# A change to a kernel

A Trainium2 kernel in raw Bass. Each change is traced through the code before it is run; then its result is given, and at the end why.

## The inputs

From the reference program:

~~~python
kernel_name = 'mk_metaformer_d2_conv_nchw2048_r4_70dbf0'
~~~

The reference program's inputs, by name, type and shape:

~~~text
x: float32 [4, 512, 16, 16]
L0_conv_w1: float32 [64, 512]
L0_conv_b1: float32 [64]
L0_conv_w2: float32 [64, 512]
L0_conv_b2: float32 [64]
L0_conv_w3: float32 [512, 512]
L0_conv_b3: float32 [512]
L0_conv_alpha: float32 [1]
L0_ffn_ln_weight: float32 [512]
L0_ffn_router_weight: float32 [512, 16]
L0_ffn_gate_up_proj: float32 [16, 512, 2048]
L0_ffn_down_proj: float32 [16, 1024, 512]
L0_ffn_shared_gate_w: float32 [512, 1024]
L0_ffn_shared_up_w: float32 [512, 1024]
L0_ffn_shared_down_w: float32 [1024, 512]
L1_conv_W: float32 [512, 512, 9, 1]
L1_conv_b: float32 [512]
L1_ffn_w1: float32 [1408, 512]
L1_ffn_w2: float32 [1408, 512]
L1_ffn_w3: float32 [512, 1408]
~~~

## The kernel

This version passes the check below. Parts that the changes do not touch are left out, as marked.

~~~python
from contextlib import ExitStack
import numpy as np
import concourse.bass as bass
from concourse import mybir
from concourse.alu_op_type import AluOpType as ALU
FP32 = mybir.dt.float32
BF16 = mybir.dt.bfloat16
U32 = mybir.dt.uint32
F16 = mybir.dt.float16
F8 = mybir.dt.float8e4
ACT = mybir.ActivationFunctionType
AX = mybir.AxisListType
P = 128
BATCH, C, IMH, IMW = 4, 512, 16, 16
SP = IMH * IMW
TOK = BATCH * SP
NT = TOK // P
KC = C // P
D = 64
EXPERTS, TOPK = 16, 4
FF = 1024
CAP = 320
MAX_ROUNDS = -(-TOK // CAP)
ROUND_SLOTS = EXPERTS * CAP
SLOTS = MAX_ROUNDS * ROUND_SLOTS
UNIT_COLS = -(-CAP // P)
SLOT_COLS = (MAX_ROUNDS * EXPERTS + 1) * UNIT_COLS
# ... lines 28 to 33 left out
GROUP = 4
ABS_PARTS = 4
ABS_TILES = 4
FH = FF // P
PIECE = 2048
PIECES = 6
RING = 3
HALF = TOK // 2
DOWN_K = 4
LOW_SCALE = 256.0
W_SCALE = 64.0
BACK_RING = 8
Z_RING = 4
# ... lines 47 to 55 left out
def rsqrt(nc, link, out, v, scale, eps, scratch):
    V, n = nc.vector, out.shape[-1]
# ... lines 58 to 60 left out
    link(V.tensor_scalar(out.bitcast(U32), t.bitcast(U32), -1.0, RSQRT_SEED, ALU.mult, ALU.add))
    for _ in range(3):
        link(V.tensor_tensor(t, out, out, ALU.mult))
# ... lines 64 to 69 stand in the diff
THIRD = CAP - 2 * P
def tiles_of(n):
    return [min(P, n - j * P) for j in range(-(-n // P))]
def attention_and_experts(nc, io, keep):
    ctx = ExitStack()
    with ctx:
        def sb(name, shape, dt=FP32):
            return ctx.enter_context(nc.sbuf_tensor(name, shape, dt))
        def bank(name):
            return ctx.enter_context(nc.psum_tensor(name, [P, 512], FP32))
        def sem(name):
            return ctx.enter_context(nc.semaphore(name))
        x_tm, ident, inv_ws, ternary = keep["x_tm"], keep["ident"], keep["inv_ws"], keep["ternary"]
        conv_hi, conv_lo = keep["conv_hi"], keep["conv_lo"]
        bias_hi, bias_lo = keep["bias_hi"], keep["bias_lo"]
# ... lines 85 to 95 left out
        conv = between[:, :, :]
        bias = x16[0:1, 0:2, :].rearrange("p a n -> p (a n)").bitcast(FP32)
        rows = sb("rows", [P, NT, C])
        got = rows
        abs_w = rows[:, GROUP:GROUP + 2, :].rearrange("p t c -> p (t c)").bitcast(BF16)
        chunks = sb("chunks", [P, CHUNK_RING, CHUNK])
# ... lines 102 to 105 left out
        early = sb("early", [P, 2 * xn_size + w3_size + small])
        xn_tm = early[:, 0:xn_size].rearrange("p (t c) -> p t c", c=C)
        xn_cm = early[:, xn_size:2 * xn_size].rearrange("p (k n) -> p k n", k=KC)
        at = 2 * xn_size
# ... lines 110 to 114 left out
        part = early[:, at + C:at + 2 * C]
        at += 2 * C
        e12 = early[0:D, at:at + 4 * SP].rearrange("p (n j s) -> p n j s", n=2, j=2)
# ... lines 118 to 124 stand in the diff
        at += NT * TOPK * P // 2
        h_hi = early[:, at:at + FH * HALF // 2].bitcast(F16).rearrange("p (m n) -> p m n", m=FH)
# ... lines 127 to 134 stand in the diff
            return early[:, first:first + NT * EXPERTS].rearrange("p (t e) -> p t e", e=EXPERTS)
        one = NT * EXPERTS
# ... lines 137 to 140 left out
        logits, elog, mask, before = [per_expert(first + i * one) for i in range(4)]
# ... lines 142 to 145 left out
        router = sb("router", [P, KC, EXPERTS])
# ... lines 147 to 155 left out
        zn_cm = sb("zn_cm", [P, 2, KC, P])
# ... lines 157 to 164 left out
        base = sb("base", [P, EXPERTS])
# ... lines 166 to 177 left out
        slots = sb("slots", [P, NT, TOPK], U32)
        rounds = sb("rounds", [P, 1], U32)
# ... lines 180 to 190 stand in the diff
        ps = bank("ps")
# ... lines 192 to 198 stand in the diff
        chunk_in = [sem(f"chunk_in{j}") for j in range(CHUNK_RING)]
        abs_ready = sem("abs_ready")
# ... lines 201 to 204 left out
        signed = sem("signed")
# ... lines 206 to 213 left out
        e_ready = sem("e_ready")
        scored = sem("scored")
        max_ready = sem("max_ready")
        prob_ready = sem("prob_ready")
# ... lines 218 to 222 left out
        x1_ready = sem("x1_ready")
        zn_ready = sem("zn_ready")
        zn_turned = sem("zn_turned")
        zn_cm_ready = sem("zn_cm_ready")
# ... lines 227 to 233 left out
        hi_ready = sem("hi_ready")
        split_ready = sem("split_ready")
# ... lines 236 to 245 stand in the diff
        x_hi_ready = sem("x_hi_ready")
        x_lo_ready = sem("x_lo_ready")
# ... lines 248 to 257 left out
        y_free = sem("y_free")
        got_in = [sem(f"got_in{j}") for j in range(BACK_RING)]
        added = sem("added")
        conv_in = sem("conv_in")
        conv_hi_ready = sem("conv_hi_ready")
        block = ctx.enter_context(nc.Block())
        FIRST, REST = range(GROUP), range(GROUP, NT)
        ROUTED = tiles_of(CAP)
# ... lines 266 to 277 stand in the diff
            return eng.value_load(rounds[0:1, 0:1], min_val=1, max_val=MAX_ROUNDS)
        def chunk_of(c):
# ... lines 280 to 285 stand in the diff
                slot = j % RING
                sp.wait_ge(split_ready, U * (2 * PIECES) + (2 * j + 2))
                for dst, src in sources:
                    sp.dma_start(dst, src).then_inc(raw_in[slot], 16)
            def pieces(U, gate, up, down, first, last):
                for j in range(first, last):
                    if j < 4:
                        load(U, j, gate_up_piece(raw[j % RING], j, gate, up))
                    else:
                        v = down_view(raw[j % RING])
                        k = (j - 4) * DOWN_K
# ... lines 297 to 309 stand in the diff
            for n in range(BATCH):
                sp.dma_start(x_cm[:, :, n * SP:(n + 1) * SP],
                             io["x"][n].rearrange("(k p) h w -> p k (h w)", p=P)).then_inc(x_in[n], 16)
            sp.wait_ge(w_in, 9 * 16)
            for c in range(3):
# ... lines 315 to 333 stand in the diff
                    gu = io["gate_up"][bass.ds(e, 1), :, :].rearrange("o (k p) f -> p (o k) f", p=P)
                    dn = io["down"][bass.ds(e, 1), :, :].rearrange("o (k p) c -> p (o k) c", p=P)
                    U = r * EXPERTS + e + 1
                    sources = (gu[:, :, 0:FF], gu[:, :, FF:2 * FF], dn)
                    pieces(U, *sources, 0, 2)
                    sp.wait_ge(gu_summed, U * FH)
                    sp.nop(nofuse=True)
                    sp.wait_ge(rows_in, U * (16 * len(ROUTED)))
# ... lines 342 to 353 left out
        def _(pool):
# ... lines 355 to 357 left out
            pool.affine_select(out=ident[:, :], in_=ident[:, :], compare_op=ALU.not_equal, fill=1.0,
                               base=0, pattern=[[-1, P]], channel_multiplier=1).then_inc(const_ready, 1)
            pool.affine_select(out=upper[:, :], in_=ones[:, :], compare_op=ALU.is_gt, fill=0.0,
                               base=0, pattern=[[1, P]], channel_multiplier=-1).then_inc(const_ready, 1)
            pool.iota(expert_ids[:, :], pattern=[[1, EXPERTS]], base=0, channel_multiplier=0,
                      allow_small_or_imprecise_dtypes=True).then_inc(const_ready, 1)
            pool.iota(base[:, :], pattern=[[CAP, EXPERTS]], base=0, channel_multiplier=0,
# ... lines 365 to 371 stand in the diff
            nc.gpsimd.partition_all_reduce(abs_all[:, :], abs_sum[:, :], P, bass.bass_isa.ReduceOp.add).then_inc(abs_summed, 1)
            def gather(u):
                pool.wait_ge(turned_in, u * (16 * len(ROUTED)))
                pool.nop(nofuse=True)
                nc.gpsimd.tensor_copy(slot_ids[:, :], lists[:, bass.ds(u * UNIT_COLS, UNIT_COLS)]).then_inc(ids_ready, 1)
# ... lines 377 to 382 left out
            def store(u):
# ... lines 384 to 390 left out
                pool.sem_inc(y_free, 1)
            def bring_back(source):
                for i in range(NT * TOPK):
                    k, t = divmod(i, NT)
                    if i >= BACK_RING:
                        pool.wait_ge(added, i - BACK_RING + 1)
# ... lines 397 to 411 stand in the diff
                store(u)
            pool.wait_ge(rows_in, n * (EXPERTS * 48) + 48)
# ... lines 414 to 419 left out
        def _(act):
            S = nc.scalar
            act.dma_start(w12[:, :, 0:D], io["w1t"].rearrange("(k p) m -> p k m", p=P)).then_inc(w_in, 16)
# ... lines 423 to 437 left out
            def relu(n):
# ... lines 439 to 441 left out
                for j in range(2):
                    S.activation(e12[:, n % 2, j, :], pe_[j * D:(j + 1) * D, 0:SP], ACT.Relu,
                                 bias=b12[:, j:j + 1]).then_inc(e_ready, 1)
            def exp(s):
                act.wait_ge(max_ready, s + 1)
                if s >= 2:
                    act.wait_ge(prob_turned, s - 1)
                S.activation(prob[:, s % 2, :], ps[:, 0:SP], ACT.Exp,
                             bias=nmax[:, s:s + 1], accum_out=psum_row[:, s:s + 1]).then_inc(prob_ready, 1)
            def turned_copy(s):
                act.wait_ge(prob_turned, s + 1)
                if s >= 2:
                    act.wait_ge(mixed, s - 1)
                S.copy(prob_t[:, s % 2, :], pt[:, 0:SP]).then_inc(prob_t_ready, 1)
            def sum_abs(c):
                i, part, k, count, width = chunk_of(c)
                act.wait_ge(chunk_in[c % CHUNK_RING], 16 * (c // CHUNK_RING + 1))
                if c:
                    act.wait_ge(abs_ready, c)
                S.activation(abs_w[:, 0:width], chunks[:, c % CHUNK_RING, 0:width], ACT.Abs,
                             accum_out=abs_part[:, i, part:part + 1]).then_inc(abs_ready, 1)
            def make_ternary(j):
                c = len(CHUNKS) + j
                i, part, k, count, width = chunk_of(c)
# ... lines 466 to 472 stand in the diff
                             saturate=False).then_inc(signed, 1)
            def zn_copy(t):
                act.wait_ge(zn_turned, t + 1)
                if t >= 2:
                    act.wait_ge(routed, t - 1)
                S.copy(zn_cm[:, t % 2, :, :],
                       zn_bank(t)[:, :].rearrange("p (k m) -> p k m", k=KC)).then_inc(zn_cm_ready, 1)
            def x_high(t):
                act.wait_ge(zn_turned, t + 1)
                S.copy(x_hi[:, :, t * P:(t + 1) * P],
                       zn_bank(t)[:, :].rearrange("p (k m) -> p k m", k=KC)).then_inc(x_hi_ready, 1)
            def hi(U, j, part):
                act.wait_ge(raw_in[j % RING], (U * (PIECES // RING) + j // RING) * 32 + 32)
                if j == 0:
                    act.wait_ge(gu_summed, U * FH)
                elif j == 1:
                    act.wait_ge(half_summed, U)
                elif j == 2:
                    act.wait_ge(y_summed, U)
                else:
                    act.wait_ge(gu_summed, U * FH + 2 * (j - 2))
                c = slice(part * PIECE // 2, (part + 1) * PIECE // 2)
                S.mul(w_hi[:, j % RING, c], raw[j % RING][:, c], W_SCALE).then_inc(hi_ready, 1)
            def silu(U, m, n):
                act.wait_ge(gu_summed, U * FH + m + 1)
                S.activation(gated[:, m % 2, 0:n], gate_ps[m % 2][:, 0:n], ACT.Silu, scale=1.0 / W_SCALE).then_inc(silu_ready, 1)
            def hidden_high(U, m, n):
                act.wait_ge(hid_ready, U * FH + m + 1 + 2)
                S.copy(h_hi[:, m, 0:n], hid[:, m % 2, 0:n]).then_inc(h_hi_ready, 1)
            def take(u):
                act.wait_ge(y_summed, u + 2)
                act.wait_ge(y_free, u + 1)
                for j in range(2):
                    S.mul(y_sb[:, j, :], y_ps[j][:, :], 1.0 / W_SCALE)
                S.copy(y_sb[0:THIRD, 2, :], y_ps[3][0:THIRD, :]).then_inc(y_taken, 1)
            def take_third(u):
# ... lines 509 to 517 stand in the diff
                    hidden_high(U, m, n)
                    if m + AHEAD < len(HALVES):
# ... lines 520 to 532 left out
            exp(2)
            sum_abs(2)
# ... lines 535 to 631 stand in the diff
                for j, half in HALVES[0:2]:
                    hi(u + 2, j, half)
# ... lines 634 to 640 left out
        def _(pe):
            T = nc.tensor
# ... lines 643 to 689 left out
            def mix(s):
                pe.wait_ge(prob_t_ready, s + 1)
                if s >= 2:
                    pe.wait_ge(x1_ready, s - 1)
                else:
                    pe.wait_ge(xn_cm_ready, NT)
                for j in range(2):
                    mm = T.matmul(pb[s % 2][:, :], prob_t[:, s % 2, j * P:(j + 1) * P],
                                  xn_tm[:, s // 2 * 2 + j, :], start=(j == 0), stop=(j == 1))
# ... lines 699 to 711 stand in the diff
                    mm = T.transpose(zn_bank(t)[:, k * P:(k + 1) * P], zn(t)[:, k * P:(k + 1) * P], ident[:, :])
# ... lines 713 to 722 stand in the diff
                pe.wait_ge(mask_ready, 1)
                T.matmul(ps[:, 0:P], upper[:, :], mask[:, :, :].rearrange("p t e -> p (t e)"), start=True, stop=True)
                T.matmul(ps[:, P:2 * P], ones[:, :], mask[:, :, :].rearrange("p t e -> p (t e)"),
                         start=True, stop=True).then_inc(counted, 1)
# ... lines 727 to 730 left out
            def add_third(m, hi_w, lo_w):
                c = slice(2 * P, CAP)
                for o in range(KC):
                    oc = slice(o * P, (o + 1) * P)
                    mm = three(third_ps[:, o, :], hi_w[:, m % DOWN_K, oc], lo_w[:, m % DOWN_K, oc], h_hi[:, m, c], h_lo[:, m, c],
                               m == 0 and o == 0, m == FH - 1, skip_group_check=True)
                return mm
# ... lines 738 to 743 stand in the diff
            def gate_up(U, m, g, n):
                j, i = divmod(m, 2)
                if i == 0 and g == 0:
                    pe.wait_ge(split_ready, U * (2 * PIECES) + 2 * (j + 1 + RING))
                if g == 0:
                    pe.wait_ge(hid_ready, U * FH + m + 1)
# ... lines 750 to 756 left out
            def down(U, tiles, d, first_unit=False, last_unit=False):
# ... lines 758 to 772 left out
                if d == 1 and last_unit:
                    steps = [(k, i) for i in range(len(tiles)) for k in range(DOWN_K)]
                    pe.wait_ge(h_ready, U * FH + FH)
                for k, i in steps:
                    m, w = d * DOWN_K + k, tiles[i]
                    c = slice(i * P, i * P + w)
                    if i == 0 and not (d == 1 and last_unit):
                        pe.wait_ge(h_ready, U * FH + m + 1)
                    mm = three(y_ps[i][0:w, :], h_hi[:, m, c], h_lo[:, m, c], hi_w[:, k, :], lo_w[:, k, :],
                               m == 0, m == FH - 1)
                    if wide and d == 0 and i == 1:
# ... lines 784 to 789 stand in the diff
                    if wide:
                        pe.wait_ge(third_ready, U)
                        pe.nop(nofuse=True)
                        for o in range(KC):
# ... lines 794 to 799 stand in the diff
                for d in range(2):
                    down(U, tiles, d, last_unit=last_unit)
# ... lines 802 to 806 left out
            for s in range(NT):
                if s + 1 < NT:
                    score(s + 1)
# ... lines 810 to 817 stand in the diff
                if s == 0:
                    for t in REST:
                        turn_xn(t)
# ... lines 821 to 826 stand in the diff
            mix(NT - 1)
            route(2)
            route(3)
            pe.wait_ge(x_lo_ready, GROUP)
            pe.wait_ge(x1_ready, NT - 1)
# ... lines 832 to 863 stand in the diff
                with pe.Else():
                    unit(u + 1, ROUTED)
            last = n * EXPERTS + 1
            pe.wait_ge(turned_in, n * (EXPERTS * 16 * len(ROUTED)) + 16 * len(SHARED))
            unit(last, SHARED, last_unit=True)
        @block.vector
        def _(dve):
            steps = [0]
            def step(ins):
                steps[0] += 1
                ins.then_inc(dve_step, 1)
            def settle():
                dve.wait_ge(dve_step, steps[0])
            def link(ins):
                step(ins)
                settle()
# ... lines 880 to 904 left out
            def add_attention(s):
# ... lines 906 to 909 left out
                V.scalar_tensor_tensor(x_tm[:, s, :], pb[s % 2][:, :], gain[:, s:s + 1], x_tm[:, s, :],
                                       ALU.mult, ALU.add).then_inc(x1_ready, 1)
                dve.wait_ge(x1_ready, s + 1)
                step(V.bn_stats(stats[:, s, :], x_tm[:, s, :]))
            def token_scales(tiles):
                t0, t1 = tiles[0], tiles[-1] + 1
                settle()
                for t in tiles:
                    step(V.bn_aggr(mv1[:, t, :], stats[:, t, :]))
                settle()
# ... lines 920 to 925 stand in the diff
                        weigh(tiles[i - 1], steps[0] - 1)
                weigh(tiles[-1], steps[0])
            def weigh(t, made):
                dve.wait_ge(dve_step, made)
                V.tensor_tensor(zn(t), zn(t), lnw[:, :], ALU.mult).then_inc(zn_ready, 1)
            def x_low(t):
                dve.wait_ge(x_hi_ready, t + 1)
                V.tensor_tensor(x_lo[:, :, t * P:(t + 1) * P], zn_bank(t)[:, :].rearrange("p (k m) -> p k m", k=KC),
                                x_hi[:, :, t * P:(t + 1) * P], ALU.subtract).then_inc(x_lo_ready, 1)
            def lo(U, j, part):
                dve.wait_ge(hi_ready, U * (2 * PIECES) + (2 * j + part + 1))
                c = slice(part * PIECE // 2, (part + 1) * PIECE // 2)
                V.scalar_tensor_tensor(w_lo[:, j % RING, c], raw[j % RING][:, c], W_SCALE, w_hi[:, j % RING, c],
                                       ALU.mult, ALU.subtract).then_inc(split_ready, 1)
            def hidden(U, m, n):
                dve.wait_ge(silu_ready, U * FH + m + 1)
                V.scalar_tensor_tensor(hid[:, m % 2, 0:n], up_ps[m % 2][:, 0:n], 1.0 / W_SCALE, gated[:, m % 2, 0:n],
                                       ALU.mult, ALU.mult).then_inc(hid_ready, 1)
            def hidden_low(U, m, n):
                dve.wait_ge(h_hi_ready, U * FH + m + 1)
                V.tensor_tensor(h_lo[:, m, 0:n], hid[:, m % 2, 0:n], h_hi[:, m, 0:n],
# ... lines 947 to 957 stand in the diff
                for t in range(NT):
                    step(V.max_index(top_at[:, t, :], top[:, t, :], logits[:, t, :]))
                best = top[:, :, 0:1]
                V.tensor_tensor(elog[:, :, :], logits[:, :, :], best.to_broadcast([P, NT, EXPERTS]), ALU.subtract).then_inc(shifted_ready, 1)
                V.tensor_tensor(etop[:, :, :], top[:, :, 0:TOPK], best.to_broadcast([P, NT, TOPK]), ALU.subtract).then_inc(shifted_ready, 1)
# ... lines 963 to 974 left out
            def affinities():
                dve.wait_ge(elog_ready, 2)
                link(V.tensor_reduce(esum[:, :], elog[:, :, :], AX.X, ALU.add))
                link(V.reciprocal(resum[:, :], esum[:, :]))
                step(V.tensor_tensor(aff[:, :, :], etop[:, :, :],
                                     resum[:, :].rearrange("p (t o) -> p t o", o=1).to_broadcast([P, NT, TOPK]), ALU.mult))
            def number():
# ... lines 982 to 995 left out
            def place():
# ... lines 997 to 1013 left out
            def find_places():
                flat = slots[:, :, :].rearrange("p t k -> p (t k)")
                link(V.tensor_copy(at_f[:, 0, :], flat))
                link(V.tensor_scalar(at_f[:, 1, :], at_f[:, 0, :], 1.0 / CAP, 0.5 / CAP - 0.5, ALU.mult, ALU.add))
                link(V.tensor_scalar(at_f[:, 1, :], at_f[:, 1, :], ROUND, None, ALU.add))
                link(V.tensor_scalar(at_f[:, 1, :], at_f[:, 1, :], -ROUND, None, ALU.add))
                link(V.scalar_tensor_tensor(at_f[:, 0, :], at_f[:, 1, :], float(UNIT_COLS * P - CAP), at_f[:, 0, :],
                                            ALU.mult, ALU.add))
                link(V.tensor_copy(at_int[:, 1, :], at_f[:, 0, :]))
# ... lines 1023 to 1032 stand in the diff
                dve.wait_ge(y_summed, 1)
                for t in range(len(SHARED)):
                    last = V.scalar_tensor_tensor(x_tm[:, t, :], y_ps[t][:, :], 1.0 / W_SCALE, x_tm[:, t, :], ALU.mult, ALU.add)
# ... lines 1036 to 1055 left out
            dve.sem_inc(hid_ready, 2)
# ... lines 1057 to 1062 left out
            row_max(1)
            add_assembly(0)
            row_max(2)
# ... lines 1066 to 1076 stand in the diff
            lo(0, 0, 0)
            add_assembly(3)
            add_attention(2)
            row_max(5)
# ... lines 1081 to 1154 stand in the diff
            with dve.Fori(0, n * EXPERTS) as u:
                unit(u + 1, CAP, lambda m: None)
# ... lines 1157 to 1162 left out
            dve.wait_ge(added, NT * TOPK)
# ... lines 1164 to 1176 left out
def scan(nc, io, keep):
    ctx = ExitStack()
    with ctx:
        def sb(name, shape, dt=FP32):
            return ctx.enter_context(nc.sbuf_tensor(name, shape, dt))
        def bank(name):
            return ctx.enter_context(nc.psum_tensor(name, [P, 512], FP32))
        def sem(name):
            return ctx.enter_context(nc.semaphore(name))
        x_tm, ident, state = keep["x_tm"], keep["ident"], keep["state"]
        conv_hi, conv_lo = keep["conv_hi"], keep["conv_lo"]
        bias_hi, bias_lo = keep["bias_hi"], keep["bias_lo"]
# ... lines 1189 to 1221 left out
        def _(act):
            S = nc.scalar
# ... lines 1224 to 1237 left out
        def _(pe):
            T = nc.tensor
# ... lines 1240 to 1281 left out
        def _(dve):
# ... lines 1283 to 1290 left out
            def chunks(new, g):
# ... lines 1292 to 1300 left out
            def one(s, new, parity):
                def add(g, out):
# ... lines 1303 to 1323 left out
def ternary_ffn(nc, io, keep):
    ctx = ExitStack()
    with ctx:
        def sb(name, shape, dt=FP32):
            return ctx.enter_context(nc.sbuf_tensor(name, shape, dt))
        def bank(name):
            return ctx.enter_context(nc.psum_tensor(name, [P, 512], FP32))
        def sem(name):
            return ctx.enter_context(nc.semaphore(name))
# ... lines 1333 to 1342 left out
        silu = sb("silu", [P, 2, 512])
# ... lines 1344 to 1393 left out
        def half(ps, n=512):
# ... lines 1395 to 1414 left out
        def _(act):
            S = nc.scalar
# ... lines 1417 to 1483 left out
        def _(pe):
            T = nc.tensor
            for t in range(NT):
                ps = (x_ps, y_ps)[t % 2]
# ... lines 1488 to 1561 left out
        def _(dve):
            V = nc.vector
            done = [0]
            def link(ins):
                done[0] += 1
                ins.then_inc(dve_step, 1)
                dve.wait_ge(dve_step, done[0])
            def step(ins):
                done[0] += 1
                ins.then_inc(dve_step, 1)
# ... lines 1572 to 1660 left out
        def sb(name, shape, dt=FP32):
            return ctx.enter_context(nc.sbuf_tensor(name, shape, dt))
# ... lines 1663 to 1667 left out
            "conv_hi": sb("conv_hi", [P, KC, C], F16),
            "conv_lo": sb("conv_lo", [P, KC, C], F16),
            "bias_hi": sb("bias_hi", [1, C], F16),
            "bias_lo": sb("bias_lo", [1, C], F16),
# ... lines 1672 to 1678 left out
def kernel(**inputs):
# ... lines 1680 to 1694 left out
    io = {k: nc.dram_tensor(f"in_{k}", v.shape, FP32, kind="ExternalInput").ap() for k, v in host.items()}
    io["tokens"] = nc.dram_tensor("tokens", (TOK, 2 * C), F16, kind="Internal").ap()
    io["slot_y"] = nc.dram_tensor("slot_y", (SLOTS, C), FP32, kind="Internal").ap()
# ... lines 1698 to 1701 left out
~~~

## The check

Each version is built for the chip and then run in the instruction-level simulator with its race detector on. The run must end, and the outputs must be finite and agree with the reference within bounds. A version can fail by a data race, a semaphore race, a deadlock, NaN or inf, wrong values, a read of memory that it has not written, or a refusal by the build. The simulator fills memory that was never written with NaN and refuses most reads of bytes that still belong to an earlier tile. The race detector takes semaphore waits and drains, with what follows from them, as order. Queue order serves between TensorE's matmuls and transposes, except in the row-tile case below; on another engine it does not order a compute instruction's write after an earlier compute instruction's read, whatever the distance. It also counts as data races, when nothing orders them, two engines on one PSUM bank and 32-partition quadrant, reads included; two matmuls from different row tiles of one tiling mode into one bank and quadrant; and two Pool instructions in which different Q7 cores both read or both write the same 16 partitions, the cores being counted from each operand's start partition. A wait on an engine's compute instruction covers its earlier compute instructions. Most reads of SBUF or PSUM bytes last written under another tensor's name are refused, padding included.

## Change 1, to the kernel above

~~~diff
--- before.py
+++ after.py
@@ -64,6 +64,7 @@
         link(V.scalar_tensor_tensor(t, t, -0.5, a, ALU.mult, ALU.mult))
         link(V.scalar_tensor_tensor(out, t, 1.5, out, ALU.add, ALU.mult))
 CHUNK = 1536
+STEPS = SLOT_COLS + 1
 CHUNK_RING = 3
 CHUNKS = [(i, part, 1 * part, 1) for i in range(2) for part in range(4)] + \
          [(2, part, 3 * part, min(3, W3 - 3 * part)) for part in range(4)]
@@ -118,7 +119,8 @@
         at += 4 * SP
         prob = early[:, at:at + 2 * SP].rearrange("p (n s) -> p n s", n=2)
         prob_t = early[:, at + 2 * SP:at + 4 * SP].rearrange("p (n s) -> p n s", n=2)
-        z16 = early[:, 0:Z_RING * C].bitcast(F16).rearrange("p (j h c) -> p j h c", j=Z_RING, h=2)
+        z16 = [part_of.bitcast(F16).rearrange("p (j h c) -> p j h c", j=GROUP, h=2) for part_of in
+               (rows[:, GROUP:NT, :].rearrange("p t c -> p (t c)"), early[:, 0:GROUP * C])]
         rows16 = early[:, Z_RING * C:(Z_RING + UNIT_COLS) * C].bitcast(F16).rearrange("p (j c) -> p j c", j=UNIT_COLS)
         at = xn_size
         at_row = early[:, at:at + NT * TOPK * P // 2].bitcast(F16).rearrange("p (i c) -> p i c", c=P)
@@ -127,8 +129,8 @@
         at += FH * HALF // 2
         h_lo = early[:, at:at + FH * HALF // 2].bitcast(F16).rearrange("p (m n) -> p m n", m=FH)
         at += FH * HALF // 2
-        at_col = early[:, at:at + NT * TOPK * SLOT_COLS // 2].bitcast(F16).rearrange("p (i c) -> p i c", c=SLOT_COLS)
-        at += NT * TOPK * SLOT_COLS // 2
+        at_col = early[:, at:at + NT * TOPK * STEPS // 2].bitcast(F16).rearrange("p (i c) -> p i c", c=STEPS)
+        at += NT * TOPK * STEPS // 2
         def per_choice(first, n):
             return early[:, first:first + n * NT * EXPERTS].rearrange("p (k t e) -> p k t e", k=n, e=EXPERTS)
         def per_expert(first):
@@ -180,11 +182,12 @@
         narrow = sb("narrow", [P, MAX_ROUNDS * EXPERTS], U32)
         token_ids = sb("token_ids", [P, NT])
         slot_ids = sb("slot_ids", [P, UNIT_COLS], U32)
-        lists = sb("lists", [P, SLOT_COLS], U32)
+        lists = sb("lists", [P, STEPS], U32)
         places = lists[:, :].bitcast(FP32)
-        place16 = sb("place16", [P, SLOT_COLS], F16)
+        place16 = sb("place16", [P, STEPS], F16)
         at_int = sb("at_int", [P, 2, NT * TOPK], U32)
         at_f = sb("at_f", [P, 2, NT * TOPK])
+        step_at = sb("step_at", [P, NT * TOPK])
         pa = [bank("pa0"), bank("pa1")]
         pb = [bank("pb0"), bank("pb1")]
         pe_ = bank("pe_")
@@ -192,7 +195,8 @@
         pt = bank("pt")
         pg = bank("pg")
         gate_ps, up_ps, y_ps = pa, pb, [ps, pt, pg, pe_]
-        list_ps = gate_ps[0][:, 0:SLOT_COLS]
+        list_ps = gate_ps[0][:, 0:STEPS]
+        logit_ps = ps[:, 512 - NT * EXPERTS:512]
         third_ps = y_ps[2][:, 0:KC * THIRD].rearrange("p (k n) -> p k n", k=KC)
         x_in = [sem(f"x_in{n}") for n in range(BATCH)]
         w_in = sem("w_in")
@@ -236,10 +240,14 @@
         half_summed = sem("half_summed")
         z_hi_ready = sem("z_hi_ready")
         z_ready = sem("z_ready")
-        tokens_out = [sem(f"tokens_out{j}") for j in range(Z_RING)]
+        tokens_out = [sem(f"tokens_out{t}") for t in range(NT)]
         turned_in = sem("turned_in")
         listed = sem("listed")
+        at_ready = sem("at_ready")
         placed = sem("placed")
+        stepped_at = sem("stepped_at")
+        bias_split = sem("bias_split")
+        more_in = [sem(f"more_in{j}") for j in range(CHUNK_RING)]
         list_summed = sem("list_summed")
         ids_ready = sem("ids_ready")
         rows_in = sem("rows_in")
@@ -266,12 +274,14 @@
         SHARED = tiles_of(HALF)
         HALVES = [(j, part) for j in range(PIECES) for part in range(2)]
         AHEAD = 5
-        MARKS = 2
+        MARKS = 4
         MARK = NT * TOPK // MARKS
         def zn(t):
             return rows[:, t, :]
         def zn_bank(t):
-            return pg if t < GROUP else (pg, pt, ps, pg)[t - GROUP]
+            return (pg, pe_)[t % 2] if t < GROUP else (pg, pe_, pt, pg)[t - GROUP]
+        def z_halves(t):
+            return z16[t // GROUP][:, t % GROUP, :, :]
         def down_view(piece):
             return piece.rearrange("p (k c) -> p k c", k=DOWN_K)
         def rounds_of(eng):
@@ -280,6 +290,9 @@
             i, part, k, count = CHUNKS[c % len(CHUNKS)]
             width = count * (C if i == 2 else W1)
             return i, part, k, count, width
+        def chunk_source(c):
+            i, part, k, count, width = chunk_of(c)
+            return io[("f1", "f2", "f3")[i]].rearrange("(k p) m -> p k m", p=P)[:, k:k + count, :]
         @block.sync
         def _(sp):
             def load(U, j, sources):
@@ -297,13 +310,10 @@
                         load(U, j, [(v[:, 0:2, :], down[:, k:k + 2, :]), (v[:, 2:4, :], down[:, k + 2:k + 4, :])])
             def load_chunk(c):
                 i, part, k, count, width = chunk_of(c)
-                if CHUNK_RING <= c < CHUNK_RING + len(CHUNKS):
+                if c >= CHUNK_RING:
                     sp.wait_ge(abs_ready, c - CHUNK_RING + 1)
-                elif c >= CHUNK_RING + len(CHUNKS):
-                    sp.wait_ge(signed, c - CHUNK_RING - len(CHUNKS) + 1)
-                source = io[("f1", "f2", "f3")[i]].rearrange("(k p) m -> p k m", p=P)
                 sp.dma_start(chunks[:, c % CHUNK_RING, 0:width].rearrange("p (k m) -> p k m", k=count),
-                             source[:, k:k + count, :]).then_inc(chunk_in[c % CHUNK_RING], 16)
+                             chunk_source(c)).then_inc(chunk_in[c % CHUNK_RING], 16)
             def turn_rows(j, source, w):
                 sp.dma_start(x16[:, :, j * P:j * P + w], source, transpose=True).then_inc(turned_in, 16)
             shared = shared_sources(io)
@@ -315,19 +325,14 @@
                 load_chunk(c)
             sp.wait_ge(x_turned, NT)
             pieces(0, *shared, 0, 2)
-            for c in range(3, 6):
+            for c in range(3, 9):
                 load_chunk(c)
+            pieces(0, *shared, 2, 3)
             sp.dma_start(conv, io["conv_w"].rearrange("(k p) m -> p k m", p=P)).then_inc(conv_in, 16)
             sp.dma_start(bias, io["conv_b"].rearrange("(a b) -> a b", a=1)).then_inc(conv_in, 16)
-            pieces(0, *shared, 2, 3)
-            for c in range(6, 15):
+            for c in range(9, 15):
                 load_chunk(c)
-            pieces(0, *shared, 3, 5)
-            for c in range(15, 18):
-                load_chunk(c)
-            pieces(0, *shared, 5, PIECES)
-            for c in range(18, 24):
-                load_chunk(c)
+            pieces(0, *shared, 3, PIECES)
             n = rounds_of(sp)
             with sp.Fori(0, n) as r:
                 with sp.Fori(0, EXPERTS) as e:
@@ -365,7 +370,7 @@
                       allow_small_or_imprecise_dtypes=True).then_inc(const_ready, 1)
             pool.iota(token_ids[:, :], pattern=[[P, NT]], base=0, channel_multiplier=1,
                       allow_small_or_imprecise_dtypes=True).then_inc(const_ready, 1)
-            pool.iota(places[:, :], pattern=[[1, SLOT_COLS]], base=0, channel_multiplier=0,
+            pool.iota(places[:, :], pattern=[[1, STEPS]], base=0, channel_multiplier=0,
                       allow_small_or_imprecise_dtypes=True).then_inc(const_ready, 1)
             pool.memset(minus_round[:, :], -ROUND).then_inc(const_ready, 1)
             pool.wait_ge(abs_added, 1)
@@ -397,15 +402,30 @@
                     pool.indirect_dma_start(
                         out=got[:, i % BACK_RING, :], out_offset=None, in_=source,
                         in_offset=bass.IndirectOffsetOnAxis(ap=slots[:, t, k:k + 1], axis=0)).then_inc(got_in[i % BACK_RING], 16)
-            pool.sem_inc(y_free, 1)
-            for t in range(NT):
+            def store_tokens(t):
                 pool.wait_ge(z_ready, t + 1)
                 pool.dma_start(io["tokens"][t * P:(t + 1) * P, :],
-                               z16[:, t % Z_RING, :, :].rearrange("p h c -> p (h c)")).then_inc(tokens_out[t % Z_RING], 16)
-            for j in range(Z_RING):
-                pool.wait_ge(tokens_out[j], 16 * (NT // Z_RING))
+                               z_halves(t).rearrange("p h c -> p (h c)")).then_inc(tokens_out[t], 16)
+            def load_chunk(c):
+                i, part, k, count, width = chunk_of(c)
+                pool.wait_ge(signed, c - CHUNK_RING - len(CHUNKS) + 1)
+                pool.dma_start(chunks[:, c % CHUNK_RING, 0:width].rearrange("p (k m) -> p k m", k=count),
+                               chunk_source(c)).then_inc(more_in[c % CHUNK_RING], 16)
+            pool.sem_inc(y_free, 1)
+            for t in FIRST:
+                store_tokens(t)
+            for c in range(15, 18):
+                load_chunk(c)
+            for t in REST:
+                store_tokens(t)
+            for c in range(18, 21):
+                load_chunk(c)
+            for t in range(NT):
+                pool.wait_ge(tokens_out[t], 16)
             pool.wait_ge(listed, 1)
             gather(0)
+            for c in range(21, 24):
+                load_chunk(c)
             n = rounds_of(pool)
             with pool.Fori(0, n * EXPERTS) as u:
                 gather(u + 1)
@@ -466,7 +486,10 @@
                 chunk = chunks[:, c % CHUNK_RING, 0:width]
                 first = k * (C if i == 2 else W1)
                 act.wait_ge(scale_ready, 1)
-                act.wait_ge(chunk_in[c % CHUNK_RING], 16 * (c // CHUNK_RING + 1))
+                if j < CHUNK_RING:
+                    act.wait_ge(chunk_in[c % CHUNK_RING], 16 * (c // CHUNK_RING + 1))
+                else:
+                    act.wait_ge(more_in[c % CHUNK_RING], 16 * (j // CHUNK_RING))
                 S.activation(chunk, chunk, ACT.Copy, bias=ROUND, scale=w_scale[:, i:i + 1]).then_inc(rounded, 1)
                 act.wait_ge(rounded, j + 1)
                 S.activation(ternary[:, i, first:first + width], chunk, ACT.Sign, bias=minus_round[:, :],
@@ -509,9 +532,13 @@
                 act.wait_ge(third_summed, u + 1)
                 S.mul(third[:, :, :], third_ps, 1.0 / W_SCALE).then_inc(third_ready, 1)
             def z_high(t):
-                if t >= Z_RING:
-                    act.wait_ge(tokens_out[t % Z_RING], 16 * (t // Z_RING))
-                S.copy(z16[:, t % Z_RING, 0, :], rows[:, t, :]).then_inc(z_hi_ready, 1)
+                act.wait_ge(zn_ready, t + 1)
+                S.copy(z_halves(t)[:, 0, :], rows[:, t, :]).then_inc(z_hi_ready, 1)
+            def make_steps(part):
+                act.wait_ge(at_ready, 1)
+                for i in range(part * MARK, (part + 1) * MARK):
+                    ins = S.activation(at_col[:, i, :], place16[:, :], ACT.Sign, bias=step_at[:, i:i + 1])
+                ins.then_inc(stepped_at, 1)
             def unit(U, n):
                 for m in range(FH):
                     silu(U, m, n)
@@ -535,97 +562,102 @@
             sum_abs(3)
             sum_abs(4)
             turned_copy(1)
-            act.wait_ge(conv_in, 32)
-            S.copy(conv_hi[:, :, :], conv).then_inc(conv_hi_ready, 1)
-            S.copy(bias_hi[:, :], bias).then_inc(conv_hi_ready, 1)
             exp(3)
-            hi(0, 0, 0)
             sum_abs(5)
             sum_abs(6)
             relu(2)
             turned_copy(2)
+            hi(0, 0, 0)
+            exp(4)
             sum_abs(7)
-            exp(4)
+            sum_abs(8)
+            turned_copy(3)
+            sum_abs(9)
             hi(0, 0, 1)
-            sum_abs(8)
-            sum_abs(9)
-            turned_copy(3)
+            exp(5)
             sum_abs(10)
-            exp(5)
             sum_abs(11)
-            hi(0, 1, 0)
             relu(3)
             turned_copy(4)
+            hi(0, 1, 0)
+            exp(6)
             hi(0, 1, 1)
-            exp(6)
-            make_ternary(0)
+            act.wait_ge(conv_in, 32)
+            S.copy(conv_hi[:, :, :], conv).then_inc(conv_hi_ready, 1)
+            S.copy(bias_hi[:, :], bias).then_inc(conv_hi_ready, 1)
             turned_copy(5)
+            z_high(0)
+            z_high(1)
+            exp(7)
             hi(0, 2, 0)
-            exp(7)
             zn_copy(0)
+            act.wait_ge(bias_split, 1)
             x_high(0)
-            make_ternary(1)
             turned_copy(6)
             zn_copy(1)
             x_high(1)
-            zn_copy(2)
-            x_high(2)
-            turned_copy(7)
-            zn_copy(3)
-            x_high(3)
-            make_ternary(2)
-            act.wait_ge(x1_ready, NT)
-            silu(0, 0, HALF)
-            z_high(0)
-            z_high(1)
-            zn_copy(4)
-            zn_copy(5)
-            hidden_high(0, 0, HALF)
-            silu(0, 1, HALF)
-            zn_copy(6)
-            zn_copy(7)
-            hidden_high(0, 1, HALF)
             z_high(2)
             z_high(3)
             hi(0, 2, 1)
+            turned_copy(7)
+            zn_copy(2)
+            x_high(2)
+            zn_copy(3)
+            x_high(3)
+            make_ternary(0)
+            act.wait_ge(x1_ready, NT)
+            silu(0, 0, HALF)
+            zn_copy(4)
+            z_high(4)
+            z_high(5)
+            zn_copy(5)
+            hidden_high(0, 0, HALF)
+            z_high(6)
+            z_high(7)
+            zn_copy(6)
+            silu(0, 1, HALF)
+            zn_copy(7)
+            hidden_high(0, 1, HALF)
+            make_ternary(1)
             silu(0, 2, HALF)
-            make_ternary(3)
             act.wait_ge(shifted_ready, 2)
             S.activation(elog[:, :, :], elog[:, :, :], ACT.Exp).then_inc(elog_ready, 1)
             S.activation(etop[:, :, :], etop[:, :, :], ACT.Exp).then_inc(elog_ready, 1)
+            hi(0, 3, 0)
             hidden_high(0, 2, HALF)
-            z_high(4)
-            z_high(5)
-            hi(0, 3, 0)
+            make_ternary(2)
             silu(0, 3, HALF)
-            make_ternary(4)
+            hi(0, 3, 1)
             hidden_high(0, 3, HALF)
-            hi(0, 3, 1)
+            make_ternary(3)
             silu(0, 4, HALF)
-            make_ternary(5)
             hidden_high(0, 4, HALF)
-            z_high(6)
-            z_high(7)
             hi(0, 4, 0)
+            make_steps(0)
             silu(0, 5, HALF)
-            make_ternary(6)
+            make_steps(1)
             hidden_high(0, 5, HALF)
             hi(0, 4, 1)
             silu(0, 6, HALF)
-            make_ternary(7)
+            make_steps(2)
             hidden_high(0, 6, HALF)
+            make_steps(3)
+            silu(0, 7, HALF)
             hi(0, 5, 0)
-            silu(0, 7, HALF)
-            make_ternary(8)
             hidden_high(0, 7, HALF)
             hi(0, 5, 1)
-            make_ternary(9)
-            make_ternary(10)
+            make_ternary(4)
             hi(1, 0, 0)
             hi(1, 0, 1)
-            make_ternary(11)
-            for j, half in HALVES[2:AHEAD]:
+            make_ternary(5)
+            make_ternary(6)
+            for j, half in HALVES[2:4]:
                 hi(1, j, half)
+            make_ternary(7)
+            make_ternary(8)
+            hi(1, *HALVES[4])
+            for j in range(9, len(CHUNKS)):
+                make_ternary(j)
             n = rounds_of(act)
             with act.Fori(0, n * EXPERTS) as u:
                 unit(u + 1, CAP)
@@ -699,13 +731,13 @@
                 mm.then_inc(mixed, 1)
             def turn_zn(t):
                 pe.wait_ge(zn_ready, t + 1)
-                if 1 <= t <= GROUP:
-                    pe.wait_ge(zn_cm_ready, t)
-                    pe.wait_ge(x_lo_ready, t)
-                elif t == GROUP + 1:
+                if t == 1:
+                    pe.wait_ge(e_ready, 2 * BATCH)
+                elif 2 <= t <= GROUP + 1:
+                    pe.wait_ge(zn_cm_ready, t - 1)
+                    pe.wait_ge(x_lo_ready, t - 1)
+                elif t == GROUP + 2:
                     pe.wait_ge(prob_t_ready, NT)
-                elif t == GROUP + 2:
-                    pe.wait_ge(prob_ready, NT)
                 elif t == GROUP + 3:
                     pe.wait_ge(zn_cm_ready, GROUP + 1)
                 for k in range(KC):
@@ -713,10 +745,8 @@
                 mm.then_inc(zn_turned, 1)
             def route(t):
                 pe.wait_ge(zn_cm_ready, t + 1)
-                if t == 0:
-                    pe.wait_ge(e_ready, 2 * BATCH)
                 for k in range(KC):
-                    mm = T.matmul(pe_[:, t * EXPERTS:(t + 1) * EXPERTS], zn_cm[:, t % 2, k, :], router[:, k, :],
+                    mm = T.matmul(logit_ps[:, t * EXPERTS:(t + 1) * EXPERTS], zn_cm[:, t % 2, k, :], router[:, k, :],
                                   start=(k == 0), stop=(k == KC - 1))
                 mm.then_inc(routed, 1)
             def count():
@@ -738,6 +768,7 @@
             def sum_lists():
                 pe.wait_ge(hid_ready, FH + 1)
                 pe.wait_ge(placed, MARKS)
+                pe.wait_ge(stepped_at, MARKS)
                 for i in range(NT * TOPK):
                     mm = T.matmul(list_ps, at_row[:, i, :], at_col[:, i, :], start=(i == 0), stop=(i == NT * TOPK - 1))
                 mm.then_inc(list_summed, 1)
@@ -784,6 +815,8 @@
                         mm = add_third(m, hi_w, lo_w)
                     if k == DOWN_K - 1 and d == 1 and last_unit:
                         mm.then_inc(y_summed, 1)
+                    if first_unit and d == 0 and k == 1 and i == len(tiles) - 1:
+                        sum_lists()
                 if d == 0:
                     mm.then_inc(half_summed, 1)
                 elif not last_unit:
@@ -794,6 +827,9 @@
                             mm = T.transpose(y_ps[3][0:THIRD, o * P:(o + 1) * P], third[:, o, :], ident[:, :])
                     mm.then_inc(y_summed, 1)
             def unit(U, tiles, last_unit=False):
+                if not last_unit:
+                    pe.wait_ge(turned_in, U * (16 * len(ROUTED)))
+                    pe.nop(nofuse=True)
                 for m in range(FH):
                     for g in range(2):
                         gate_up(U, m, g, sum(tiles))
@@ -810,8 +846,6 @@
                 assemble(s)
                 if s % 2 == 0 and s + 2 < NT:
                     reduce(s // 2 + 1)
-                if s == 7:
-                    route(0)
                 if s >= 6:
                     turn_zn(2 * (s - 6))
                 turn_prob(s)
@@ -821,6 +855,7 @@
                 else:
                     mix(s - 1)
                 if s == 7:
+                    route(0)
                     route(1)
                 if s >= 6:
                     turn_zn(2 * (s - 6) + 1)
@@ -832,32 +867,28 @@
             gate_up(0, 0, 0, HALF)
             gate_up(0, 0, 1, HALF)
             pe.wait_ge(x1_ready, NT)
+            turn_zn(4)
             gate_up(0, 1, 0, HALF)
-            turn_zn(4)
             turn_zn(5)
+            turn_zn(6)
+            route(4)
+            turn_zn(7)
             gate_up(0, 1, 1, HALF)
-            route(4)
             route(5)
-            turn_zn(6)
-            turn_zn(7)
-            gate_up(0, 2, 0, HALF)
             route(6)
             route(7)
+            gate_up(0, 2, 0, HALF)
             gate_up(0, 2, 1, HALF)
             gate_up(0, 3, 0, HALF)
+            count()
             gate_up(0, 3, 1, HALF)
-            gate_up(0, 4, 0, HALF)
-            count()
-            gate_up(0, 4, 1, HALF)
-            for m in range(5, FH):
+            for m in range(4, FH):
                 gate_up(0, m, 0, HALF)
                 gate_up(0, m, 1, HALF)
             down(0, SHARED, 0, first_unit=True)
-            sum_lists()
             down(0, SHARED, 1, first_unit=True)
             n = rounds_of(pe)
             with pe.Fori(0, n * EXPERTS) as u:
-                pe.wait_ge(turned_in, (u + 1) * (16 * len(ROUTED)))
                 few = pe.value_load(narrow[0:1, bass.ds(u, 1)], min_val=0, max_val=1)
                 with pe.If(few > 0):
                     unit(u + 1, tiles_of(NARROW))
@@ -920,6 +951,8 @@
                 rsqrt(nc, link, rstd1[:, t0:t1], mv1[:, t0:t1, 1], BOTH_SCALE, BOTH_EPS, scratch)
             def make_tokens(tiles):
                 for i, t in enumerate(tiles):
+                    if t >= GROUP:
+                        dve.wait_ge(tokens_out[t - GROUP], 16)
                     step(V.tensor_scalar(zn(t), x_tm[:, t, :], mv1[:, t, 0:1], rstd1[:, t:t + 1],
                                          ALU.subtract, ALU.mult))
                     if i:
@@ -947,11 +980,11 @@
                                 ALU.subtract).then_inc(h_ready, 1)
             def z_low(t):
                 dve.wait_ge(z_hi_ready, t + 1)
-                V.tensor_tensor(z16[:, t % Z_RING, 1, :], rows[:, t, :], z16[:, t % Z_RING, 0, :],
+                V.tensor_tensor(z_halves(t)[:, 1, :], rows[:, t, :], z_halves(t)[:, 0, :],
                                 ALU.subtract).then_inc(z_ready, 1)
             def choose():
                 dve.wait_ge(routed, NT)
-                link(V.tensor_copy(logits[:, :, :], pe_[:, 0:NT * EXPERTS].rearrange("p (t e) -> p t e", e=EXPERTS)))
+                link(V.tensor_copy(logits[:, :, :], logit_ps.rearrange("p (t e) -> p t e", e=EXPERTS)))
                 for t in range(NT):
                     step(V.max(top[:, t, :], logits[:, t, :]))
                 settle()
@@ -1023,10 +1056,10 @@
                 step(V.tensor_scalar(at_int[:, 0, :], at_int[:, 1, :], P - 1, None, ALU.bitwise_and))
                 link(V.tensor_scalar(at_int[:, 1, :], at_int[:, 1, :], P.bit_length() - 1, None, ALU.logical_shift_right))
                 link(V.tensor_copy(at_f[:, :, :], at_int[:, :, :]))
+                V.tensor_scalar(step_at[:, :], at_f[:, 1, :], -1.0, -0.5, ALU.mult, ALU.add).then_inc(at_ready, 1)
             def mark(part):
                 for i in range(part * MARK, (part + 1) * MARK):
-                    V.tensor_scalar(at_row[:, i, :], place16[:, 0:P], at_f[:, 0, i:i + 1], None, ALU.is_equal)
-                    ins = V.tensor_scalar(at_col[:, i, :], place16[:, :], at_f[:, 1, i:i + 1],
+                    ins = V.tensor_scalar(at_row[:, i, :], place16[:, 0:P], at_f[:, 0, i:i + 1],
                                           token_ids[:, i // TOPK:i // TOPK + 1], ALU.is_equal, ALU.mult)
                 ins.then_inc(placed, 1)
             def add_shared():
@@ -1066,11 +1099,6 @@
             add_assembly(1)
             add_attention(0)
             row_max(3)
-            dve.wait_ge(conv_hi_ready, 2)
-            link(V.tensor_tensor(conv, conv, conv_hi[:, :, :], ALU.subtract))
-            link(V.tensor_tensor(bias, bias, bias_hi[:, :], ALU.subtract))
-            step(V.tensor_scalar(conv_lo[:, :, :], conv, LOW_SCALE, None, ALU.mult))
-            step(V.tensor_scalar(bias_lo[:, :], bias, LOW_SCALE, None, ALU.mult))
             add_assembly(2)
             add_attention(1)
             row_max(4)
@@ -1081,74 +1109,80 @@
             lo(0, 0, 1)
             add_assembly(4)
             add_attention(3)
+            token_scales(FIRST)
             dve.wait_ge(abs_ready, 3 * ABS_PARTS)
             V.tensor_reduce(abs_sum[:, :], abs_part[:, :, :], AX.X, ALU.add).then_inc(abs_added, 1)
-            token_scales(FIRST)
             row_max(6)
             make_tokens(FIRST)
             add_assembly(5)
             add_attention(4)
+            lo(0, 1, 0)
             dve.wait_ge(abs_summed, 1)
             link(V.tensor_scalar(inv_ws[:, :], abs_all[:, :], 1.0 / (C * W1), QEPS, ALU.mult, ALU.max))
             V.reciprocal(w_scale[:, :], inv_ws[:, :]).then_inc(scale_ready, 1)
             row_max(7)
-            lo(0, 1, 0)
-            x_low(0)
+            dve.wait_ge(conv_hi_ready, 2)
+            link(V.tensor_tensor(conv, conv, conv_hi[:, :, :], ALU.subtract))
+            link(V.tensor_tensor(bias, bias, bias_hi[:, :], ALU.subtract))
+            step(V.tensor_scalar(conv_lo[:, :, :], conv, LOW_SCALE, None, ALU.mult))
+            V.tensor_scalar(bias_lo[:, :], bias, LOW_SCALE, None, ALU.mult).then_inc(bias_split, 1)
+            settle()
+            z_low(0)
+            z_low(1)
             add_assembly(6)
             add_attention(5)
+            lo(0, 1, 1)
+            x_low(0)
             x_low(1)
-            x_low(2)
+            z_low(2)
+            z_low(3)
             add_assembly(7)
             add_attention(6)
+            lo(0, 2, 0)
+            x_low(2)
             x_low(3)
             add_attention(7)
             token_scales(REST)
             make_tokens(REST)
-            lo(0, 1, 1)
             hidden(0, 0, HALF)
-            z_low(0)
+            lo(0, 2, 1)
             hidden_low(0, 0, HALF)
-            z_low(1)
-            lo(0, 2, 0)
+            for t in REST:
+                z_low(t)
             hidden(0, 1, HALF)
-            z_low(2)
             hidden_low(0, 1, HALF)
-            z_low(3)
-            lo(0, 2, 1)
+            choose()
             hidden(0, 2, HALF)
-            choose()
+            affinities()
             hidden_low(0, 2, HALF)
             lo(0, 3, 0)
-            affinities()
             hidden(0, 3, HALF)
-            z_low(4)
-            z_low(5)
+            number()
             hidden_low(0, 3, HALF)
             lo(0, 3, 1)
-            number()
+            place()
             hidden(0, 4, HALF)
-            place()
+            find_places()
             hidden_low(0, 4, HALF)
-            z_low(6)
-            z_low(7)
+            mark(0)
             lo(0, 4, 0)
-            find_places()
             hidden(0, 5, HALF)
-            mark(0)
+            mark(1)
             hidden_low(0, 5, HALF)
             lo(0, 4, 1)
             hidden(0, 6, HALF)
-            mark(1)
+            mark(2)
             hidden_low(0, 6, HALF)
+            mark(3)
+            hidden(0, 7, HALF)
             lo(0, 5, 0)
-            hidden(0, 7, HALF)
             hidden_low(0, 7, HALF)
+            dve.wait_ge(list_summed, 1)
+            link(V.tensor_copy(places[:, :], list_ps))
+            link(V.tensor_tensor(places[:, 0:SLOT_COLS], places[:, 1:STEPS], places[:, 0:SLOT_COLS], ALU.subtract))
+            V.tensor_scalar(lists[:, 0:SLOT_COLS], places[:, 0:SLOT_COLS], 0.5, None, ALU.mult).then_inc(listed, 1)
             lo(0, 5, 1)
-            lo(1, 0, 0)
-            lo(1, 0, 1)
-            dve.wait_ge(list_summed, 1)
-            V.tensor_copy(lists[:, :], list_ps).then_inc(listed, 1)
-            for j, half in HALVES[2:AHEAD]:
+            for j, half in HALVES[0:AHEAD]:
                 lo(1, j, half)
             add_shared()
             n = rounds_of(dve)
~~~

### Trace

1. The hunks, in order.
- STEPS = 196. z16 is now two halves, rows[:, 4:8] and early[:, 0:2048]. at_col, lists and place16 grow to 196 columns; step_at is new.
- list_ps is 196 wide. logit_ps is ps[:, 384:512].
- New semaphores: tokens_out[0..7], at_ready, stepped_at, bias_split, more_in. MARKS becomes 4. zn_bank uses pg, pe_ and pt.
- SP loads only chunks 0..14 and ends with `pieces(0, *shared, 3, PIECES)`. Pool takes chunks 15..23 on more_in.
- ACT gets z_high with a zn_ready wait, make_steps, and a new order.
- PE changes the turn_zn waits, routes into ps, moves sum_lists inside down, and moves the turned_in wait into unit.
- DVE gets a tokens_out wait in make_tokens, a step_at write, a mark without at_col, a list difference, and a new order.

2. z16[0] over rows[:, 4:8]. Slot t occupies row 4+t: 2 * 512 fp16 = 2048 bytes, one fp32 row. abs_w covers rows 4 and 5. Does z_high(0) overwrite it unordered? z_high(0) waits zn_ready 1, and DVE waited `abs_ready, 3 * ABS_PARTS` = 12 before make_tokens(FIRST). Ordered. zn(4) overwrites slot 0 after `tokens_out[0], 16`; Pool issued that store after z_ready 1, which follows z_high(0) and z_low(0). zn(7) is closed likewise by tokens_out[3].

3. z16[1] over early[:, 0:2048], formerly xn_tm tiles 0..3. z_high(4) follows `act.wait_ge(x1_ready, NT)`, so every mix is finished.

4. List arithmetic. step_at = -col - 0.5, so Sign(c + step_at) is -1 for c <= col and +1 from col+1. The difference of neighbours is twice the token, and times 0.5 it is the token. Unused places give 0. Sums stay below 196 * 1023, about 200,000, exact in fp32; tokens up to 1023 and ±1 are exact in fp16. Columns that hold tokens run to 191, and column 195 supplies the last difference. The subtract reads places[1:196] and writes places[0:195]. The Trainium skill says that tensor_tensor has no two-port mode, so the ascending overlap holds. The links around it order the three instructions.

5. Banks. route(0) writes ps at s = 7 after turn_prob(7) has been issued, whose opening lines are left out. turn_zn(1) into pe_ waits e_ready 8, all relu reads. t=2..5 wait zn_cm_ready and x_lo_ready of t-1, which covers bank user t-2. t=6 into pt waits prob_t_ready 8. t=7 into pg waits zn_cm_ready 5, the copy of tile 4. These printed reuses are covered.

6. sum_lists into pa0. It waits hid_ready 9, which with the initial 2 means hidden(0,6), hence silu(0,6), pa0's last reader. Unit 1 writes pa0 after `turned_in` 48, which follows gather(0), `listed`, and so the DVE copy out. Closed.

7. The turned_in wait now comes after PE's value_load of narrow. Is narrow still ordered? sum_lists has waited `placed` 4, the last mark, behind place() and find_places() on DVE. If narrow is written in number() or place(), whose bodies are left out, that wait covers it.

8. Chunk hand-off. j=0..2 use chunks 12..14 on chunk_in, reaching 16 * 5 = 80. j=3 uses more_in[0] at 16; j=11 uses more_in[2] at 48. Pool load_chunk(15) waits signed 1, and load_chunk(21) waits signed 7, make_ternary(6). That one uses chunk 18, loaded after signed 4. No cycle appears.

9. The removed SP loads took waits with them. The next SP instruction is `n = rounds_of(sp)`. Its body is only `return eng.value_load(rounds[0:1, 0:1], min_val=1, max_val=MAX_ROUNDS)`; lines 277 and 278 are adjacent, so no wait hides there. What now orders it behind the writer of rounds?

10. The old order. load_chunk(23) waited `signed, c - CHUNK_RING - len(CHUNKS) + 1` = 9, make_ternary(8), issued after silu(0,7) waited gu_summed 8. gate_up(0,7) waited hid_ready 8, which is hidden(0,5). DVE issued that after number(), place() and find_places(). So rounds was written before SP read it.

11. The new order. SP's chunk waits reach only abs_ready 12, for c = 14. Its last piece is j = 5, with `split_ready, 2 * 5 + 2` = 12. gate_up demands 2 * (0 + 1 + 3) = 8 for the first two lo calls, so split_ready starts at 6. The value 12 is therefore six lo calls: lo(0,0,0) to lo(0,2,1).

12. DVE position of lo(0,2,1). It stands right after hidden(0,0), before z_low of REST, hidden(0,1) and choose(). The round count depends on the expert counts, which need choose(), count() on PE, then number() or place(). The writing line is left out, but a data-dependent count cannot be stored before choose(). Nothing SP waits on reaches that far.

13. Could the piece DMAs delay SP? dma_start only issues; SP waits on no raw_in. It reaches value_load soon after lo(0,2,1). DVE must still do four z_low, three hidden steps with low parts, the 16-expert top selection, affinities, and a PE round trip. On any plausible timing the load reads rounds before its first write. A fill pattern there is not an integer in 1..4.

14. The other engines. Pool reads rounds after `listed`. PE reads it after `placed` 4. ACT reads it after silu(0,7), whose chain passes place(). Only SP is exposed.

15. Weighing. The list arithmetic, token aliasing and chunk hand-off hold on the printed lines. The fault is SP's value_load of rounds, left without an ordering wait once chunks 15..23 moved to Pool. It is also a data race with DVE's write, but the read comes first in time, on bytes not yet written, so an unwritten read or out-of-range value is the likelier first report, with the race second.

Verdict before the run: it reads memory that it has not written, or goes out of bounds (chance of passing: 9 in 100).

### Result

The version read memory that it had not written, or went out of bounds.

~~~text
RuntimeError: Attempt to read data for sbuf tensor rounds (id: 61) accessed memory that's uninitialized
~~~

## Trying a fix

Steps 9 to 13 found this fault: `eng.value_load(rounds[0:1, 0:1], ...)` on SP meets `rounds` (id: 61) uninitialized. The repair must order SP behind its DVE writer. `at_ready` ends `find_places()`, later than `number()` and `place()`; `placed` or `listed` would only hold SP longer.

~~~diff
--- before.py
+++ after.py
@@ -334,4 +334,5 @@
                 load_chunk(c)
             pieces(0, *shared, 3, PIECES)
+            sp.wait_ge(at_ready, 1)
             n = rounds_of(sp)
             with sp.Fori(0, n) as r:
~~~

The one increment of at_ready follows every DVE step that likely writes rounds, and the old order also held SP only past find_places(). All shared pieces of unit 0 and chunks 0 to 14 are issued before the new wait, so DVE needs nothing from SP beyond it to reach the increment of at_ready, and no cycle appears. The remaining risk is a second fault that the early stop hid: the new bank sharing, the token halves over rows, or values from the list difference. The printed waits cover those, so a pass is likely. Chance of passing: 83 in 100.

The patched version passed the check.

The run confirms that the added wait is enough for the checker; the patched version was not run on a chip. The patch cures the fault and gives up no part of the change. `wait_ge(placed, 1)` would also do, later. The try's "the old order also held SP only past find_places()" is too weak: before `make_ternary(8)` ACT issued `hidden_high(0, 6)`, which waited `hid_ready` 6 + 1 + 2 = 9, that is `hidden(0, 6)`, and DVE issued that after `mark(0)`. The old order therefore held SP past `mark(0)`, and the patch asks for less but still enough. That `rounds` is written by the end of `find_places()` rests on left-out lines. "The printed waits cover those" goes too far: the opening lines of `turn_prob` are left out, and waits cover no values.

## Why change 1 failed

In the passing kernel SP's load of `rounds` was protected only indirectly, by the `signed` waits of its chunk loads, the last of them in `load_chunk(23)`. The rule that decides the case, refusal of unwritten reads, is the checker's. A wait on an engine's compute instruction covers its earlier compute instructions, so one increment at the end of `find_places()` is enough. The Trainium skill ("Trainium Architecture — The Big Picture") calls unsynchronised concurrent access to one memory a real hazard, so on a chip SP could take a stale trip count (not run).

The trace in hindsight. The verdict before the run was right, and by the real cause. Step 9 found the bare `rounds_of(sp)`; steps 10 to 12 decided it by comparing the old bound, `signed` 9, with the new one, `split_ready` 12. Recounted, both hold: 23 - 3 - 12 + 1 = 9, and 6 + 6 = 12. Steps 7, 10, 12 and 14 rest on left-out lines for the writers of `narrow` and `rounds`; step 13 is an estimate of timing, which the message bears out. The passing run settles the open doubts of steps 5 and 7 for the checker: the route into `ps` and the later `turned_in` wait stand in the patched version.

To carry over. When loads move from one queue to another, list the waits that leave with them, and for each later access to shared memory on the old queue, a register load included, check that the waits that remain still order it behind the accesses it depends on.
